# A change to a kernel

A Trainium2 kernel in Tile for eight cores. Each change is traced through the code before it is run; then its result is given, and at the end why.

## The inputs

From the reference program:

~~~python
kernel_name = 'mk_macaron_d1_jaxref_r4_137a34'
_drawn_inputs = setup_float32
def setup_float32(seed: int=0):
    np.random.seed(seed)
    _w = jnp.asarray
    def _L0_attn_setup():
        import jax, jax.numpy as jnp
        import numpy as np
        B, N, C = (4, 1370, 256)
        H, DH = (16, C // 16)
        N_ROPE = 1369
        def _rotate_half(x):
            x1, x2 = jnp.split(x, 2, axis=-1)
            return jnp.concatenate([-x2, x1], axis=-1)
        def _rope_apply(x, sin, cos):
            return x * cos + _rotate_half(x) * sin
        key = jax.random.key(0)
        ks = jax.random.split(key, 7)
        return {'x': jax.random.normal(ks[0], (B, N, C), dtype=jnp.float32), 'sin': jax.random.normal(ks[1], (N_ROPE, DH), dtype=jnp.float32), 'cos': jax.random.normal(ks[2], (N_ROPE, DH), dtype=jnp.float32), 'w_qkv': jax.random.normal(ks[3], (C, 3 * C), dtype=jnp.float32) * C ** (-0.5), 'b_qkv': jax.random.normal(ks[4], (3 * C,), dtype=jnp.float32) * 0.02, 'w_proj': jax.random.normal(ks[5], (C, C), dtype=jnp.float32) * C ** (-0.5), 'b_proj': jax.random.normal(ks[6], (C,), dtype=jnp.float32) * 0.02}
    _L0_attn_in = _L0_attn_setup()
    def _L0_ffn_setup():
        import jax, jax.numpy as jnp
        import numpy as np
        B, T, D, F_FF, E, TOP_K = (8, 512, 256, 1024, 8, 2)
        CAP_FACTOR = 1.25
        key = jax.random.key(0)
        ks = jax.random.split(key, 7)
        s = 0.02
        return {'x': jax.random.normal(ks[0], (B, T, D), dtype=jnp.float32), 'w_router': jax.random.normal(ks[1], (D, E), dtype=jnp.float32) * s, 'b_router': jnp.zeros((E,), dtype=jnp.float32), 'w1': jax.random.normal(ks[2], (E, D, F_FF), dtype=jnp.float32) * s, 'b1': jnp.zeros((E, F_FF), dtype=jnp.float32), 'w2': jax.random.normal(ks[3], (E, F_FF, D), dtype=jnp.float32) * s, 'b2': jnp.zeros((E, D), dtype=jnp.float32)}
    _L0_ffn_in = _L0_ffn_setup()
    _d = {'L0_attn_x': _L0_attn_in['x'], 'L0_attn_sin': _L0_attn_in['sin'], 'L0_attn_cos': _L0_attn_in['cos'], 'L0_attn_w_qkv': _L0_attn_in['w_qkv'], 'L0_attn_b_qkv': _L0_attn_in['b_qkv'], 'L0_attn_w_proj': _L0_attn_in['w_proj'], 'L0_attn_b_proj': _L0_attn_in['b_proj'], 'L0_ffn_w_router': _L0_ffn_in['w_router'], 'L0_ffn_b_router': _L0_ffn_in['b_router'], 'L0_ffn_w1': _L0_ffn_in['w1'], 'L0_ffn_b1': _L0_ffn_in['b1'], 'L0_ffn_w2': _L0_ffn_in['w2'], 'L0_ffn_b2': _L0_ffn_in['b2']}
    _x0 = _d['L0_attn_x']
    _d['L0_attn_x'] = jax.random.normal(jax.random.fold_in(jax.random.key(0), 1), (2, 2048, 256), dtype=_x0.dtype)
    del _x0
    return _d
def setup_float32(seed=0):
    import zlib
    import numpy as np
    out = dict(_drawn_inputs(seed))
    spreads = {'L0_ffn_b_router': (0.0, 0.1), 'L0_ffn_b1': (0.0, 0.318), 'L0_ffn_b2': (0.0, 0.1)}
    factors = {}
    for name, (base, spread) in spreads.items():
        noise = np.random.default_rng([zlib.crc32(name.encode()), seed]).standard_normal(out[name].shape)
        drawn = base * np.exp(spread * noise) if base else spread * noise
        out[name] = jnp.asarray(drawn.astype(out[name].dtype))
    for name, factor in factors.items():
        out[name] = (out[name] * factor).astype(out[name].dtype)
    return out
def setup_inputs():
    return {k: jnp.asarray(v).astype(jnp.bfloat16) for k, v in setup_float32(0).items()}
~~~

## The kernel

This version passes the check below.

~~~python
import numpy as np
import ml_dtypes
import concourse.bass as bass
from concourse import mybir
from concourse.kernels.custom_comms.mesh import tile_mesh_allgather_device, tile_mesh_alltoall_device
BF = mybir.dt.bfloat16
F32 = mybir.dt.float32
U32 = mybir.dt.uint32
ALU = mybir.AluOpType
ACTF = mybir.ActivationFunctionType
AX = mybir.AxisListType
GROUPS = [list(range(8))]
CAP = 640
def input_shard_spec():
    return {}
NS = 112
ENG_PE = mybir.EngineType.PE
def _consts():
    p = np.arange(128)
    ident = np.eye(128)
    ustrict = (p[:, None] < p[None, :]).astype(np.float32)
    ones = np.ones((128, 128))
    perm = ((p[:, None] == p[None, :] + 16) & (p[None, :] % 32 < 16)).astype(np.float32)
    return np.concatenate([ident, ustrict, ones, perm], axis=1).astype(ml_dtypes.bfloat16)
def kernel(tc, ins, outs):
    nc = tc.nc
    x, out = ins["L0_attn_x"][:], outs[0][:]
    V, A, P, T, SP = nc.vector, nc.scalar, nc.gpsimd, nc.tensor, nc.sync
    pid = nc.sync.partition_id()
    cb_d = nc.inline_tensor(_consts(), name="cbf")
    sm_d = nc.inline_tensor(np.tile(np.arange(8.0), (128, 4)).astype(np.float32), name="cio8")
    iota_d = nc.inline_tensor(np.repeat(np.arange(1.0, NS + 1), 8)[None, :].astype(ml_dtypes.bfloat16), name="ciota")
    pre_d = nc.inline_tensor(np.concatenate([np.ones((679, 16)), np.zeros((679, 16))], axis=1).astype(ml_dtypes.bfloat16), name="cpre")
    mk_d = nc.inline_tensor((np.arange(8)[None, :] < np.arange(8)[:, None]).astype(ml_dtypes.bfloat16), name="mkc")
    with (
        tc.sbuf_pool(name="w", bufs=1) as wp,
        tc.sbuf_pool(name="sb", bufs=1) as sb,
        tc.sbuf_pool(name="rot", bufs=2) as rp,
        tc.sbuf_pool(name="pp", bufs=4) as ppool,
        tc.psum_pool(name="big", bufs=3) as big,
        tc.psum_pool(name="acc", bufs=2) as accp,
        tc.tile_pool(name="dram", bufs=1, space=bass.MemoryType.DRAM) as dp,
        tc.manual_schedule(engines={ENG_PE, mybir.EngineType.SP}),
    ):
        def ps_big(dtype=F32):
            return big.tile([128, 1024], dtype, name="psb", tag="big")
        def ps_acc():
            return accp.tile([128, 512], F32, name="psa", tag="acc")
        xb = sb.tile([128, 4, 256], BF, name="xb")
        xv = x.rearrange("b n d -> (b n) d").rearrange("(i p c) d -> c p i d", c=8, p=128)
        SP.dma_start(out=xb[:], in_=xv[bass.ds(pid, 1)].squeeze(0))
        wrb = wp.tile([128, 2, 8], BF, name="wrb")
        A.dma_start(out=wrb[:], in_=ins["L0_ffn_w_router"][:].rearrange("(k p) e -> p k e", p=128))
        cb = wp.tile([128, 512], BF, name="cb")
        A.dma_start(out=cb[:], in_=cb_d[:, :])
        ident, ustrict, ones, perm = (cb[:, k * 128:(k + 1) * 128] for k in range(4))
        brt = wp.tile([128, 8], BF, name="brt")
        A.dma_start(out=brt[:], in_=ins["L0_ffn_b_router"][:].partition_broadcast(128))
        io8 = wp.tile([128, 32], F32, name="io8")
        A.dma_start(out=io8[:], in_=sm_d[:, :])
        iota8 = io8[:].rearrange("p (i e) -> p i e", e=8)
        maskc = wp.tile([128, 8], BF, name="maskc")
        SP.dma_start(out=maskc[:], in_=mk_d[bass.ds(pid, 1), :].squeeze(0).partition_broadcast(128))
        iotaE = wp.tile([128, NS, 8], BF, name="iotaE")
        SP.dma_start(out=iotaE[:].rearrange("p s e -> p (s e)"), in_=iota_d[0, :].partition_broadcast(128))
        w1all = wp.tile([128, 8, 2, 1024], BF, name="w1all")
        w2all = wp.tile([128, 8, 8, 256], BF, name="w2all")
        w1t = [w1all[:, e] for e in range(8)]
        w2t = [w2all[:, e] for e in range(8)]
        def load_expert(e, gate=None):
            d = SP.dma_start(out=w1t[e], in_=ins["L0_ffn_w1"][e].rearrange("(k p) f -> p k f", p=128))
            if gate is not None:
                tc.add_manual_dep(d.ins, gate.ins.name, mybir.DependencyInfo(mybir.DependencyClass.Sync, mybir.DependencyReason.DATA), reason="weights behind the choice exchange")
            SP.dma_start(out=w2t[e], in_=ins["L0_ffn_w2"][e].rearrange("(c p) d -> p c d", p=128))
        b1r = wp.tile([64, 128], BF, name="b1r")
        b2t = wp.tile([128, 8, 256], BF, name="b2t")
        wqkv = wp.tile([128, 2, 768], BF, name="wqkv")
        bqkv = wp.tile([1, 768], BF, name="bqkv")
        bpt = wp.tile([1, 256], BF, name="bpt")
        wpj = wp.tile([128, 4, 256], BF, name="wpj")
        csd = dp.tile([2048, 32], BF, name="csd")
        csn = wp.tile([128, 2, 32], BF, name="csn")
        SP.dma_start(out=b1r[:], in_=ins["L0_ffn_b1"][:].rearrange("e (c f) -> (e c) f", c=8))
        load_expert(0)
        SP.dma_start(out=b2t[:].rearrange("p e d -> p (e d)"), in_=ins["L0_ffn_b2"][:].rearrange("e d -> (e d)").partition_broadcast(128))
        def qkv_loads():
            SP.dma_start(out=wqkv[:], in_=ins["L0_attn_w_qkv"][:].rearrange("(k p) f -> p k f", p=128))
            SP.dma_start(out=bqkv[:], in_=ins["L0_attn_b_qkv"][:].unsqueeze(0))
            SP.dma_start(out=csd[0:679, :], in_=pre_d[:, :])
            SP.dma_start(out=csd[679:2048, 0:16], in_=ins["L0_attn_cos"][:, :])
            SP.dma_start(out=csd[679:2048, 16:32], in_=ins["L0_attn_sin"][:, :])
        def late_loads(gate):
            for e in range(1, 8):
                load_expert(e, gate)
                gate = None
                if e == 3:
                    qkv_loads()
            csv = csd[:, :].rearrange("(u p c) s -> c p u s", p=128, c=8)
            SP.dma_start(out=csn[:], in_=csv[bass.ds(pid, 1)].squeeze(0))
            SP.dma_start(out=bpt[:], in_=ins["L0_attn_b_proj"][:].unsqueeze(0))
            wpv = ins["L0_attn_w_proj"][:].rearrange("(g h d) c -> h d g c", g=4, h=4)
            for h in range(4):
                SP.dma_start(out=wpj[32 * h:32 * h + 16, :, :], in_=wpv[h])
        mhalf = wp.tile([128, 4], F32, name="mhalf")
        P.memset(mhalf[:], -0.5)
        P.memset(wpj[:], 0.0)
        v1all = sb.tile([128, 2, 8, 4, 32], BF, name="v1all")
        P.memset(v1all[:], 1.0)
        SS = sb.tile([128, 8192], BF, name="SS")
        S, Sw = (SS[:, o_:o_ + 4096].rearrange("p (i s e) -> p i s e", i=4, e=8) for o_ in (0, 4096))
        P.memset(Sw[:, :, NS:128, :], 0.0)
        def warm(n, src):
            w = ps_big()
            for _ in range(n):
                T.matmul(w[:, 0:512], lhsT=src[:, 0:128], rhs=src[:, 0:512], start=True, stop=True)
        pcs0 = ps_acc()
        for k in range(2):
            T.matmul(pcs0[:, 0:8], lhsT=ones, rhs=wrb[:, k, :], start=(k == 0), stop=(k == 1))
        wc = wp.tile([128, 2, 8], F32, name="wc")
        V.scalar_tensor_tensor(out=wc[:], in0=pcs0[:, 0:8].unsqueeze(1).to_broadcast([128, 2, 8]), scalar=-1.0 / 256, in1=wrb[:], op0=ALU.mult, op1=ALU.add)
        wch = wp.tile([128, 2, 8], BF, name="wch")
        V.tensor_copy(out=wch[:], in_=wc[:])
        wcl = wp.tile([128, 2, 8], BF, name="wcl")
        V.tensor_tensor(out=wcl[:], in0=wc[:], in1=wch[:], op=ALU.subtract)
        def stats(src, i, mv):
            st = rp.tile([128, 6], F32, name="st", tag="st")
            V.bn_stats(out=st[:], in_=src[:, i, :])
            V.bn_aggr(out=mv[:, i, :], in_=st[:])
        def rstd(mv, rs, sl):
            n = len(range(*sl.indices(4)))
            P.tensor_scalar(out=rs[:, sl], in0=mv[:, sl, 1], scalar1=1e-5, scalar2=None, op0=ALU.add)
            P.tensor_tensor(out=rs[:, sl], in0=rs[:, sl], in1=mhalf[:, 0:n], op=ALU.pow)
        class St:
            pass
        def alloc_state(nm):
            s = St()
            for n_, sh, dt_ in (("mv", [128, 4, 2], F32), ("rs", [128, 4], F32), ("lg", [128, 4, 8], F32), ("mx", [128, 4, 8], F32), ("ix", [128, 4, 8], U32),
                                ("ixf", [128, 4, 2], F32), ("m0", [128, 4, 8], BF), ("m1", [128, 4, 8], BF), ("mm", [128, 4, 8], BF),
                                ("gt", [128, 4, 8], F32), ("gs", [128, 4], F32), ("xn", [128, 4, 256], BF), ("lo", [128, 4, 256], BF), ("hi", [128, 4, 256], BF)):
                setattr(s, n_, sb.tile(sh, dt_, name=n_ + nm, tag=n_))
            return s
        def front(s, src, tl, split):
            n = len(tl)
            sl = slice(tl[0], tl[-1] + 1, tl[1] - tl[0])
            if split:
                for i in tl:
                    A.copy(out=s.hi[:, i, :], in_=src[:, i, :])
                    P.tensor_tensor(out=s.lo[:, i, :], in0=src[:, i, :], in1=s.hi[:, i, :], op=ALU.subtract)
                parts = [(s.hi, (wch, wcl)), (s.lo, (wch,))]
            else:
                parts = [(src, (wch, wcl))]
            xts = []
            for pi, (sx, ws_) in enumerate(parts):
                pt = ps_big(BF)
                for j, i in enumerate(tl):
                    for k in range(2):
                        T.transpose(out=pt[:, (j * 2 + k) * 128:(j * 2 + k + 1) * 128], in_=sx[:, i, k * 128:(k + 1) * 128], identity=ident)
                xt = sb.tile([128, n * 256], BF, name="xt", tag=f"xt{n}{pi}")
                h_ = n * 128
                A.copy(out=xt[:, 0:h_], in_=pt[:, 0:h_])
                A.copy(out=xt[:, h_:2 * h_], in_=pt[:, h_:2 * h_])
                xts.append(xt)
            for i in tl:
                stats(src, i, s.mv)
            rstd(s.mv, s.rs, sl)
            pl = ps_acc()
            for j in range(n):
                seq = [(xt, w_, k) for xt, (_, ws_) in zip(xts, parts) for w_ in ws_ for k in range(2)]
                for q, (xt, w_, k) in enumerate(seq):
                    T.matmul(pl[:, j * 8:(j + 1) * 8], lhsT=xt[:, (j * 2 + k) * 128:(j * 2 + k + 1) * 128], rhs=w_[:, k, :], start=(q == 0), stop=(q == len(seq) - 1))
            lg, mx, ix = s.lg, s.mx, s.ix
            sh = [128, n, 8]
            V.tensor_tensor(out=lg[:, sl, :], in0=pl[:, 0:8 * n].rearrange("p (i e) -> p i e", e=8), in1=s.rs[:, sl].unsqueeze(2).to_broadcast(sh), op=ALU.mult)
            V.tensor_tensor(out=lg[:, sl, :], in0=lg[:, sl, :], in1=brt[:].unsqueeze(1).to_broadcast(sh), op=ALU.add)
            for i in tl:
                V.max(out=mx[:, i, :], in_=lg[:, i, :])
                V.max_index(out=ix[:, i, :], in_max=mx[:, i, :], in_values=lg[:, i, :])
            V.tensor_copy(out=s.ixf[:, sl, :], in_=ix[:, sl, 0:2])
            V.tensor_tensor(out=s.m0[:, sl, :], in0=iota8[:, 0:n, :], in1=s.ixf[:, sl, 0:1].to_broadcast(sh), op=ALU.is_equal)
            V.tensor_tensor(out=s.m1[:, sl, :], in0=iota8[:, 0:n, :], in1=s.ixf[:, sl, 1:2].to_broadcast(sh), op=ALU.is_equal)
            V.tensor_tensor(out=s.mm[:, sl, :], in0=s.m0[:, sl, :], in1=s.m1[:, sl, :], op=ALU.add)
            return xts[0]
        def side(s, src, tl):
            n = len(tl)
            sl = slice(tl[0], tl[-1] + 1, tl[1] - tl[0])
            sh = [128, n, 8]
            for i in tl:
                V.tensor_scalar(out=s.xn[:, i, :], in0=src[:, i, :], scalar1=s.mv[:, i, 0:1], scalar2=s.rs[:, i:i + 1], op0=ALU.subtract, op1=ALU.mult)
            V.tensor_tensor(out=s.gt[:, sl, :], in0=s.lg[:, sl, :], in1=s.mx[:, sl, 0:1].to_broadcast(sh), op=ALU.subtract)
            A.activation(out=s.gt[:, sl, :], in_=s.gt[:, sl, :], func=ACTF.Exp)
            V.tensor_reduce(out=s.gs[:, sl], in_=s.gt[:, sl, :], axis=AX.X, op=ALU.add)
            V.reciprocal(out=s.gs[:, sl], in_=s.gs[:, sl])
            V.tensor_tensor(out=s.gt[:, sl, :], in0=s.gt[:, sl, :], in1=s.gs[:, sl].unsqueeze(2).to_broadcast(sh), op=ALU.mult)
        def build_s(key):
            for i in range(4):
                V.tensor_tensor(out=S[:, i, 0:NS], in0=iotaE[:], in1=key[:, i:i + 1, :].to_broadcast([128, NS, 8]), op=ALU.is_equal)
        ovf = [None]
        def flag_value(kmx):
            pf = ps_big(BF)
            T.transpose(out=pf[0:1, 0:128], in_=kmx[:], identity=ident)
            fl = sb.tile([1, 2], F32, name="fl", tag="fl")
            V.tensor_reduce(out=fl[:, 0:1], in_=pf[0:1, 0:128], axis=AX.X, op=ALU.max)
            V.tensor_scalar(out=fl[:, 1:2], in0=fl[:, 0:1], scalar1=NS + 0.5, scalar2=None, op0=ALU.is_gt)
            fi = sb.tile([1, 1], mybir.dt.int32, name="fi", tag="fi")
            V.tensor_copy(out=fi[:], in_=fl[:, 1:2])
            ovf[0] = nc.values_load(fi[0:1, 0:1], min_val=0, max_val=1)
        def experts(xn, wb, dst, src, hooks={}):
            bufT = sb.tile([128, 2, 8, NS], BF, name="bufT", tag="bufT")
            hs = NS // 2
            pbs = [ps_big(), ps_big()]
            for i in range(4):
                for k in range(2):
                    for hf in range(2):
                        T.matmul(pbs[k][:, hf * 512:hf * 512 + hs * 8], lhsT=xn[:, i, k * 128:(k + 1) * 128], rhs=S[:, i, hf * hs:(hf + 1) * hs, :].rearrange("p s e -> p (s e)"), start=(i == 0), stop=(i == 3))
            for k in range(2):
                for hf in range(2):
                    o_, i_ = bufT[:, k, :, hf * hs:(hf + 1) * hs].rearrange("p e s -> p s e"), pbs[k][:, hf * 512:hf * 512 + hs * 8].rearrange("p (s e) -> p s e", e=8)
                    if k == 0:
                        V.tensor_copy(out=o_, in_=i_)
                    else:
                        A.copy(out=o_, in_=i_)
            for i in range(4):
                (V if i < 2 else P).tensor_tensor(out=Sw[:, i, 0:NS], in0=S[:, i, 0:NS], in1=wb[:, i:i + 1, :].to_broadcast([128, NS, 8]), op=ALU.mult)
            ST = sb.tile([128, 4, 8, 128], BF, name="ST", tag="ST")
            def st_build(i):
                pst = ps_big(BF)
                for e in range(8):
                    T.transpose(out=pst[:, e * 128:(e + 1) * 128], in_=Sw[:, i, :, e], identity=ident)
                if i % 2 == 0:
                    V.tensor_copy(out=ST[:NS, i], in_=pst[:NS].rearrange("p (e t) -> p e t", e=8))
                else:
                    A.copy(out=ST[:NS, i], in_=pst[:NS].rearrange("p (e t) -> p e t", e=8))
            hsb, gl = {}, {}
            def w1_stage(e):
                h = ps_big()
                hv = h[:].rearrange("p (c s) -> p c s", s=128)
                hsb[e] = rp.tile([128, 8, NS], F32, name="hsb", tag="hsb")
                gl[e] = rp.tile([128, 8, NS], BF, name="gl", tag="gl")
                for c in range(8):
                    for k in range(2):
                        T.matmul(hv[:, c, 0:NS], lhsT=w1t[e][:, k, c * 128:(c + 1) * 128], rhs=bufT[:, k, e, :], start=(k == 0), stop=(k == 1))
                for q in range(2):
                    V.tensor_tensor(out=hsb[e][:, 4 * q:4 * q + 4, :], in0=hv[:, 4 * q:4 * q + 4, 0:NS], in1=b1c[:, e * 8 + 4 * q:e * 8 + 4 * q + 4].unsqueeze(2).to_broadcast([128, 4, NS]), op=ALU.add)
                    last_gelu[0] = A.activation(out=gl[e][:, 4 * q:4 * q + 4, :], in_=hsb[e][:, 4 * q:4 * q + 4, :], func=ACTF.Gelu)
            w1_stage(0)
            w1_stage(1)
            st_build(0)
            st_build(1)
            st_build(2)
            st_build(3)
            y = [ps_acc(), ps_acc()]
            obs = {}
            def w2_stage(e):
                o = ps_big()
                for c in range(8):
                    T.matmul(o[:NS, 0:256], lhsT=gl[e][:, c, :], rhs=w2t[e][:, c, :], start=(c == 0), stop=(c == 7))
                obs[e] = rp.tile([128, 256], BF, name="ob", tag="ob")
                V.tensor_tensor(out=obs[e][:NS], in0=o[:NS, 0:256], in1=b2t[:NS, e, :], op=ALU.add)
            def comb(e):
                for i in (0, 2, 1, 3):
                    T.matmul(y[i % 2][:, (i // 2) * 256:(i // 2) * 256 + 256], lhsT=ST[:NS, i, e, :], rhs=obs[e][:NS], start=(e == 0 and i < 2), stop=(e == 7), skip_group_check=True)
            for e in range(8):
                if e >= 1 and e + 1 < 8:
                    w1_stage(e + 1)
                if e in hooks:
                    hooks[e]()
                w2_stage(e)
                if e:
                    comb(e - 1)
            comb(7)
            for hf in range(2):
                V.tensor_tensor(out=dst[:, hf::2, :], in0=src[:, hf::2, :], in1=y[hf][:].rearrange("p (i d) -> p i d", d=256), op=ALU.add)
        def one_expert(e, xn, keyf, wb, dst):
            ks = rp.tile([128, 4], BF, name="ks", tag="ks")
            V.tensor_copy(out=ks[:], in_=keyf[:, :, bass.ds(e, 1)].squeeze(2))
            kw_ = rp.tile([128, 4], BF, name="kw", tag="kw")
            V.tensor_copy(out=kw_[:], in_=wb[:, :, bass.ds(e, 1)].squeeze(2))
            w1s = SS[:, 1024:3072].rearrange("p (k f) -> p k f", k=2)
            V.tensor_copy(out=w1s, in_=w1all[:, bass.ds(e, 1)].squeeze(1))
            w2s = SS[:, 3072:5120].rearrange("p (c f) -> p c f", c=8)
            V.tensor_copy(out=w2s, in_=w2all[:, bass.ds(e, 1)].squeeze(1))
            b1s = sb.tile([128, 8], F32, name="b1s", tag="b1s")
            V.tensor_copy(out=b1s[:], in_=b1c[:].rearrange("p (e c) -> p e c", c=8)[:, bass.ds(e, 1)].squeeze(1))
            b2s = SS[:, 6912:7168]
            V.tensor_copy(out=b2s, in_=b2t[:, bass.ds(e, 1)].squeeze(1))
            Se = SS[:, 0:1024].rearrange("p (w i s) -> p w i s", w=2, i=4)
            V.memset(Se, 0.0)
            V.tensor_tensor(out=Se[:, 0, :, 0:NS], in0=iotaE[:, :, 0].unsqueeze(1).to_broadcast([128, 4, NS]), in1=ks[:].unsqueeze(2).to_broadcast([128, 4, NS]), op=ALU.is_equal)
            V.tensor_tensor(out=Se[:, 1, :, 0:NS], in0=Se[:, 0, :, 0:NS], in1=kw_[:].unsqueeze(2).to_broadcast([128, 4, NS]), op=ALU.mult)
            pb = ps_big()
            for k in range(2):
                for i in range(4):
                    T.matmul(pb[:, k * 512:k * 512 + 128], lhsT=xn[:, i, k * 128:(k + 1) * 128], rhs=Se[:, 0, i, :], start=(i == 0), stop=(i == 3))
            be = SS[:, 6656:6912].rearrange("p (k s) -> p k s", k=2)
            V.tensor_copy(out=be, in_=pb[:].rearrange("p (k s) -> p k s", k=2)[:, :, 0:128])
            pst = accp.tile([128, 1024], BF, name="psst", tag="acc")
            for i in range(4):
                T.transpose(out=pst[:, i * 128:(i + 1) * 128], in_=Se[:, 1, i, :], identity=ident)
            STe = SS[:, 6144:6656].rearrange("p (i t) -> p i t", i=4)
            V.tensor_copy(out=STe, in_=pst[:, 0:512].rearrange("p (i t) -> p i t", i=4))
            h = ps_big()
            hv = h[:].rearrange("p (c s) -> p c s", s=128)
            for c in range(8):
                for k in range(2):
                    T.matmul(hv[:, c, :], lhsT=w1s[:, k, c * 128:(c + 1) * 128], rhs=be[:, k, :], start=(k == 0), stop=(k == 1))
            ge = SS[:, 5120:6144].rearrange("p (c s) -> p c s", c=8)
            for c in range(8):
                A.activation(out=ge[:, c, :], in_=hv[:, c, :], func=ACTF.Gelu, bias=b1s[:, c:c + 1])
            o = ps_big()
            for c in range(8):
                T.matmul(o[:, 0:256], lhsT=ge[:, c, :], rhs=w2s[:, c, :], start=(c == 0), stop=(c == 7))
            oe = rp.tile([128, 256], BF, name="ob", tag="ob")
            V.tensor_tensor(out=oe[:], in0=o[:, 0:256], in1=b2s, op=ALU.add)
            for i in range(4):
                py = ps_acc()
                T.matmul(py[:, 0:256], lhsT=STe[:, i, :], rhs=oe[:], start=True, stop=True)
                V.tensor_tensor(out=dst[:, i, :], in0=dst[:, i, :], in1=py[:, 0:256], op=ALU.add)
        def ffn(s, src, dst, nm, last_tl, warm_src, after_recv=None, post=None, mid=lambda: None, **kw):
            mm, gt, gs, xn = s.mm, s.gt, s.gs, s.xn
            mall = sb.tile([128, 8, 32], BF, name="mall", tag="mall")
            tile_mesh_allgather_device(tc, mall[:], mm[:].rearrange("p i e -> p (i e)"), "R p f -> S p R f", replica_groups=GROUPS)
            side(s, src, last_tl)
            A.preload_act_table(ACTF.Gelu)
            rhs2 = sb.tile([128, 4, 16], BF, name="rhs2", tag="rhs2")
            V.tensor_copy(out=rhs2[:, :, 8:16], in_=mm[:])
            warm(14, warm_src)
            with nc.allow_low_precision(reason="small integer counts, exact in bf16"):
                gate = V.tensor_reduce(out=rhs2[:, :, 0:8], in_=mall[:].rearrange("p c (i e) -> p i e c", e=8), axis=AX.X, op=ALU.add)
            if after_recv:
                after_recv(gate)
            mym = sb.tile([128, 8, 32], BF, name="mym", tag="mym")
            P.tensor_tensor(out=mym[:], in0=mall[:], in1=maskc[:].unsqueeze(2).to_broadcast([128, 8, 32]), op=ALU.mult)
            pp = ps_acc()
            r2 = rhs2[:].rearrange("p i e -> p (i e)")
            T.matmul(pp[:, 0:64], lhsT=ustrict, rhs=r2, start=True, stop=False, skip_group_check=True)
            T.matmul(pp[:, 16:64], lhsT=ones, rhs=r2[:, 0:48], start=False, stop=False, skip_group_check=True)
            T.matmul(pp[:, 32:64], lhsT=ones, rhs=r2[:, 0:32], start=False, stop=False, skip_group_check=True)
            T.matmul(pp[:, 48:64], lhsT=ones, rhs=r2[:, 0:16], start=False, stop=False, skip_group_check=True)
            ppv = pp[:, 0:64].rearrange("p (i e) -> p i e", e=16)
            for c in range(8):
                T.matmul(ppv[:, :, 0:8], lhsT=ident, rhs=mym[:, c, :].rearrange("p (i e) -> p i e", e=8), start=False, stop=(c == 7), skip_group_check=True)
            warm(4, warm_src)
            kp = sb.tile([128, 4, 8], F32, name="kp", tag="kp")
            V.scalar_tensor_tensor(out=kp[:], in0=ppv[:, :, 0:8], scalar=CAP - 0.5, in1=mm[:], op0=ALU.is_lt, op1=ALU.mult)
            key = sb.tile([128, 4, 8], BF, name="key", tag="key")
            V.scalar_tensor_tensor(out=key[:], in0=ppv[:, :, 8:16], scalar=1.0, in1=kp[:], op0=ALU.add, op1=ALU.mult)
            keyf = sb.tile([128, 4, 8], F32, name="keyf", tag="keyf")
            build_s(key)
            V.scalar_tensor_tensor(out=keyf[:], in0=ppv[:, :, 8:16], scalar=1.0, in1=kp[:], op0=ALU.add, op1=ALU.mult)
            W = sb.tile([128, 4, 8], F32, name="W", tag="W")
            V.tensor_tensor(out=W[:], in0=gt[:], in1=kp[:], op=ALU.mult)
            V.tensor_reduce(out=gs[:], in_=W[:], axis=AX.X, op=ALU.add)
            V.tensor_scalar(out=gs[:], in0=gs[:], scalar1=1e-6, scalar2=None, op0=ALU.max)
            V.reciprocal(out=gs[:], in_=gs[:])
            wb = sb.tile([128, 4, 8], BF, name="wb", tag="wb")
            V.scalar_tensor_tensor(out=wb[:], in0=W[:], scalar=0.5, in1=gs[:].unsqueeze(2).to_broadcast([128, 4, 8]), op0=ALU.mult, op1=ALU.mult)
            def flag_part():
                kmx = sb.tile([128, 1], BF, name="kmx", tag="kmx")
                V.tensor_reduce(out=kmx[:], in_=key[:].rearrange("p i e -> p (i e)"), axis=AX.X, op=ALU.max)
                return kmx
            kmx = flag_part()
            experts(xn, wb, dst, src, hooks={0: lambda: flag_value(kmx), 7: mid}, **kw)
            with tc.If(ovf[0] != 0):
                with tc.For_i(0, 4):
                    V.tensor_scalar(out=keyf[:], in0=keyf[:], scalar1=float(-NS), scalar2=None, op0=ALU.add)
                    with tc.For_i(0, 8) as e:
                        one_expert(e, xn, keyf, wb, dst)
                P.memset(Sw[:, :, NS:128, :], 0.0)
            if post:
                post()
        last_gelu = [None]
        sa = alloc_state("a")
        x1 = sb.tile([128, 4, 256], F32, name="x1")
        xta = front(sa, xb, [0, 1, 2, 3], False)
        b1c = wp.tile([128, 64], F32, name="b1c")
        pb1 = ps_big(BF)
        T.transpose(out=pb1[:, 0:64], in_=b1r[:], identity=ident[0:64, 0:64])
        V.tensor_copy(out=b1c[:], in_=pb1[:, 0:64])
        wqk = wp.tile([128, 2, 4, 128], BF, name="wqk")
        wqr = wp.tile([128, 2, 4, 128], BF, name="wqr")
        bqk = wp.tile([1, 4, 128], BF, name="bqk")
        bqr = wp.tile([1, 4, 128], BF, name="bqr")
        csr = wp.tile([128, 2, 2, 8, 16], BF, name="csr")
        bcol = wp.tile([128, 8], F32, name="bcol")
        cst = wp.tile([128, 2, 256], BF, name="cst")
        def regroup(dst, dstr, src):
            for g in range(4):
                s = src.rearrange("p (q g h d) -> p g h q d", q=2, g=4, h=4)[:, g]
                d = dst[:, g].rearrange("p (h q d) -> p h q d", h=4, q=2)
                r = dstr[:, g].rearrange("p (h q d) -> p h q d", h=4, q=2)
                P.tensor_copy(out=d, in_=s)
                P.tensor_copy(out=r[:, :, :, 8:16], in_=s[:, :, :, 0:8])
                P.tensor_scalar(out=r[:, :, :, 0:8], in0=s[:, :, :, 8:16], scalar1=-1.0, scalar2=None, op0=ALU.mult)
        def qkv_prep_pool(gate):
            late_loads(gate)
            for k in range(2):
                regroup(wqk[:, k], wqr[:, k], wqkv[:, k, 0:512])
            regroup(bqk, bqr, bqkv[:, 0:512])
            P.tensor_copy(out=csr[:], in_=csn[:].rearrange("p u (s d) -> p u s d", s=2).unsqueeze(3).to_broadcast([128, 2, 2, 8, 16]))
        def qkv_prep_pe():
            pbias = ps_big()
            for g in range(4):
                T.matmul(pbias[:, g:g + 1], lhsT=bqk[0:1, g, :], rhs=ones[0:1, 0:1], start=True, stop=True)
                T.matmul(pbias[:, 4 + g:5 + g], lhsT=bqr[0:1, g, :], rhs=ones[0:1, 0:1], start=True, stop=True)
            for s_ in range(2):
                for u in range(2):
                    T.matmul(pbias[:, 512 + (s_ * 2 + u) * 128:512 + (s_ * 2 + u + 1) * 128], lhsT=csr[:, u, s_].rearrange("p a d -> p (a d)"), rhs=ident, start=True, stop=True)
            A.copy(out=bcol[:], in_=pbias[:, 0:8])
            A.copy(out=cst[:], in_=pbias[:, 512:1024].rearrange("p (s j) -> p s j", s=2))
        mv1 = sb.tile([128, 4, 2], F32, name="mv1")
        rs1 = sb.tile([128, 4], F32, name="rs1")
        xn1 = sb.tile([128, 4, 256], BF, name="xn1", tag="hi")
        xnT = sb.tile([128, 2, 2, 256], BF, name="xnT", tag="lo")
        snd, rcv, kz, v1 = [], [], [], []
        for u in range(2):
            snd.append(sb.tile([128, 8, 192], BF, name=f"snd{u}"))
            rcv.append(sb.tile([128, 8, 192], BF, name=f"rcv{u}"))
            kz.append(sb.tile([128, 8, 128], BF, name=f"kz{u}"))
            v1.append(v1all[:, u])
        def ln_stats(u):
            for i in (u, u + 2):
                stats(x1, i, mv1)
            rstd(mv1, rs1, slice(u, 4, 2))
        def ln_post():
            with tc.manual_schedule(engines={mybir.EngineType.DVE}):
                ln_stats(0)
                ln_stats(1)
                for i in (0, 2, 1, 3):
                    V.tensor_scalar(out=xn1[:, i, :], in0=x1[:, i, :], scalar1=mv1[:, i, 0:1], scalar2=rs1[:, i:i + 1], op0=ALU.subtract, op1=ALU.mult)
        def tr_pair(u):
            ptb = ps_big(BF)
            for b in range(2):
                for k in range(2):
                    T.transpose(out=ptb[:, k * 256 + b * 128:k * 256 + (b + 1) * 128], in_=xn1[:, 2 * b + u, k * 128:(k + 1) * 128], identity=ident)
            A.copy(out=xnT[:, u], in_=ptb[:, 0:512].rearrange("p (k t) -> p k t", k=2))
        def qkv_pair(u):
            for gp in range(2):
                pq = ps_big()
                for gg in range(2):
                    g = gp * 2 + gg
                    for w_, o_ in ((wqk, 0), (wqr, 256)):
                        for k in range(2):
                            T.matmul(pq[:, gg * 512 + o_:gg * 512 + o_ + 256], lhsT=w_[:, k, g, :], rhs=xnT[:, u, k, :], start=(k == 0), stop=(k == 1))
                qa = rp.tile([128, 2, 2, 128], BF, name="qa", tag="qa")
                qr = rp.tile([128, 2, 2, 128], BF, name="qr", tag="qr")
                pqv = pq[:].rearrange("p (g w b j) -> p g w b j", g=2, w=2, b=2)
                cv = [cst[:, w:w + 1, u * 128:(u + 1) * 128] for w in range(2)]
                for gg in range(2):
                    g = gp * 2 + gg
                    A.activation(out=qa[:, gg], in_=pqv[:, gg, 0], func=ACTF.Identity, bias=bcol[:, g:g + 1])
                    V.scalar_tensor_tensor(out=qr[:, gg], in0=pqv[:, gg, 1], scalar=bcol[:, 4 + g:5 + g], in1=cv[1].to_broadcast([128, 2, 128]), op0=ALU.add, op1=ALU.mult)
                V.tensor_tensor(out=qa[:].rearrange("p g b j -> p (g b) j"), in0=qa[:].rearrange("p g b j -> p (g b) j"), in1=cv[0].to_broadcast([128, 4, 128]), op=ALU.mult)
                V.tensor_tensor(out=snd[u][:].rearrange("p (b g) f -> p g b f", b=2)[:, gp * 2:gp * 2 + 2, :, 0:128], in0=qa[:], in1=qr[:], op=ALU.add)
                if gp == 0:
                    pv = ps_acc()
                    for b in range(2):
                        T.matmul(pv[:, b * 256:(b + 1) * 256], lhsT=ones[0:1, :], rhs=bqkv[0:1, 512:768], start=(b == 0), stop=False, skip_group_check=True)
                        for k in range(2):
                            T.matmul(pv[:, b * 256:(b + 1) * 256], lhsT=xnT[:, u, k, b * 128:(b + 1) * 128], rhs=wqkv[:, k, 512:768], start=False, stop=(k == 1), skip_group_check=True)
                    A.copy(out=snd[u][:].rearrange("p (b g) f -> p b g f", b=2)[:, :, :, 128:192], in_=pv[:].rearrange("p (b g d) -> p b g d", b=2, g=4))
            tile_mesh_alltoall_device(tc, rcv[u][:], snd[u][:], replica_groups=GROUPS)
            P.tensor_copy(out=v1[u][:, :, :, 0:16], in_=rcv[u][:, :, 128:192].rearrange("p r (a d) -> p r a d", d=16))
        def kz_pair(u):
            pk = ps_big()
            for q in range(2):
                T.matmul(pk[:, q * 512:(q + 1) * 512], lhsT=perm, rhs=rcv[u][:, q * 4:q * 4 + 4, 0:128], start=True, stop=True)
                (V.tensor_copy if u else A.copy)(out=kz[u][:, q * 4:q * 4 + 4, :], in_=pk[:, q * 512:(q + 1) * 512].rearrange("p (r j) -> p r j", r=4))
        ffn(sa, xb, x1, "a", [0, 1, 2, 3], xta, after_recv=qkv_prep_pool, post=ln_post, mid=qkv_prep_pe)
        pl_ = A.preload_act_table_set("natural_log_exp_and_others")
        tc.add_manual_dep(pl_.ins, last_gelu[0].ins.name, mybir.DependencyInfo(mybir.DependencyClass.Sync, mybir.DependencyReason.DATA), reason="table switch after the last gelu")
        warm(10, xta)
        tr_pair(0)
        warm(2, xta)
        qkv_pair(0)
        tr_pair(1)
        qkv_pair(1)
        with tc.high_priority(offset=200):
            kz_pair(0)
        ro = sb.tile([128, 8, 256], BF, name="ro")
        x2 = sb.tile([128, 4, 256], F32, name="x2")
        sc_ = alloc_state("c")
        oaccs = {}
        def qk_stage(qb, kt):
            u, r = kt // 8, kt % 8
            scs = [ps_big(), ps_big()]
            for h in range(4):
                T.matmul(scs[h // 2][:, (h % 2) * 512:(h % 2 + 1) * 512], lhsT=kz[u][32 * h:32 * h + 32, r, :],
                         rhs=rcv[qb // 2][32 * h:32 * h + 32, :, (qb % 2) * 64:(qb % 2 + 1) * 64], start=True, stop=True)
            pes = []
            for pr in range(2):
                pe = ppool.tile([128, 1024], BF, name="pe", tag="pe")
                A.activation(out=pe[:], in_=scs[pr][:], func=ACTF.Exp, scale=0.25)
                pes.append(pe)
            return pes
        def pv_stage(qb, kt, pes):
            u, r = kt // 8, kt % 8
            if kt == 0:
                oaccs[qb] = ps_acc()
            for h in range(4):
                T.matmul(oaccs[qb][32 * h:32 * h + 32, :], lhsT=v1[u][:, r, h, :], rhs=pes[h // 2][:, (h % 2) * 512:(h % 2 + 1) * 512],
                         start=(kt == 0), stop=(kt == 15), skip_group_check=True)
        def normalise(qb):
            os_ = rp.tile([128, 16, 32], F32, name="os", tag="os")
            V.transpose(out=os_[:].rearrange("p a b -> p (a b)"), in_=oaccs[qb][:])
            rd = rp.tile([128, 16], F32, name="rd", tag="rd")
            V.reciprocal(out=rd[:], in_=os_[:, :, 16])
            oq = rp.tile([128, 16, 32], BF, name="oq", tag="oq")
            V.tensor_tensor(out=oq[:], in0=os_[:], in1=rd[:].unsqueeze(2).to_broadcast([128, 16, 32]), op=ALU.mult)
            on = rp.tile([128, 8, 64], BF, name="on", tag="on")
            V.transpose(out=on[:].rearrange("p r j -> p (r j)"), in_=oq[:].rearrange("p a b -> p (a b)"))
            tile_mesh_alltoall_device(tc, ro[:, :, qb * 64:(qb + 1) * 64], on[:], replica_groups=GROUPS)
        def proj(u):
            for b in range(2):
                i = 2 * b + u
                pj = ps_acc()
                T.matmul(pj[:, 0:256], lhsT=ones[0:1, :], rhs=bpt[:], start=True, stop=False)
                for g in range(4):
                    T.matmul(pj[:, 0:256], lhsT=ro[:, b * 4 + g, u * 128:(u + 1) * 128], rhs=wpj[:, g, :], start=False, stop=(g == 3))
                V.tensor_tensor(out=x2[:, i, :], in0=x1[:, i, :], in1=pj[:, 0:256], op=ALU.add)
        steps = [(qb, kt) for qb in range(4) for kt in range(16)]
        prev = None
        for (qb, kt) in steps:
            pes = qk_stage(qb, kt)
            if prev is not None:
                pv_stage(*prev)
                if prev[1] == 15:
                    normalise(prev[0])
            if (qb, kt) == (0, 5):
                kz_pair(1)
            if (qb, kt) == (2, 8):
                proj(0)
            if (qb, kt) == (2, 11):
                xtc = front(sc_, x2, [0, 2], True)
                side(sc_, x2, [0, 2])
            prev = (qb, kt, pes)
        pv_stage(*prev)
        normalise(3)
        warm(7, xta)
        proj(1)
        warm(3, xta)
        xtd = front(sc_, x2, [1, 3], True)
        ob = sb.tile([128, 4, 256], BF, name="outb")
        ffn(sc_, x2, ob, "c", [1, 3], xta)
        oall = SS[:].rearrange("p (r f) -> p r f", r=8)
        ov = out.rearrange("b n d -> (b n) d").rearrange("(i p c) d -> i p c d", c=8, p=128)
        for i in range(4):
            tile_mesh_allgather_device(tc, oall[:, :, i * 256:(i + 1) * 256], ob[:, i, :], "R p f -> S p R f", replica_groups=GROUPS)
            (SP if i % 2 == 0 else A).dma_start(out=ov[i], in_=oall[:, :, i * 256:(i + 1) * 256])
~~~

## The check

Each version is built for the chip and then run in the instruction-level simulator with its race detector on. The run must end, and the outputs must be finite and agree with the reference within bounds. A version can fail by a data race, a semaphore race, a deadlock, NaN or inf, wrong values, a read of memory that it has not written, or a refusal by the build. The simulator fills memory that was never written with NaN and refuses most reads of bytes that still belong to an earlier tile. Tile gives a tile its slot at its first write; tiles of one tag take their slots in the order in which the code first writes them, while other ready work may be reordered; a deadlock over slots is found when the kernel is built.

## Change 1, to the kernel above

~~~diff
--- before.py
+++ after.py
@@ -14,6 +14,7 @@
 def input_shard_spec():
     return {}
 NS = 112
+SAFE = (75.0 * 4.0) ** 2
 ENG_PE = mybir.EngineType.PE
 def _consts():
     p = np.arange(128)
@@ -21,14 +22,18 @@
     ustrict = (p[:, None] < p[None, :]).astype(np.float32)
     ones = np.ones((128, 128))
     perm = ((p[:, None] == p[None, :] + 16) & (p[None, :] % 32 < 16)).astype(np.float32)
-    return np.concatenate([ident, ustrict, ones, perm], axis=1).astype(ml_dtypes.bfloat16)
+    bsel = np.zeros((128, 8))
+    for r in range(128):
+        bsel[r, (r // 32) + (0 if r % 32 < 16 else 4)] = 1.0
+    return np.concatenate([ident, ustrict, ones, perm, bsel], axis=1).astype(ml_dtypes.bfloat16)
 def kernel(tc, ins, outs):
     nc = tc.nc
     x, out = ins["L0_attn_x"][:], outs[0][:]
     V, A, P, T, SP = nc.vector, nc.scalar, nc.gpsimd, nc.tensor, nc.sync
     pid = nc.sync.partition_id()
     cb_d = nc.inline_tensor(_consts(), name="cbf")
-    sm_d = nc.inline_tensor(np.tile(np.arange(8.0), (128, 4)).astype(np.float32), name="cio8")
+    rows = np.arange(128) % 32
+    sm_d = nc.inline_tensor(np.concatenate([np.tile(np.arange(8.0), (128, 4)), np.eye(128)[:, 0:8], (rows < 16)[:, None], ((rows == 16) | (rows == 17))[:, None]], axis=1).astype(np.float32), name="cio8")
     iota_d = nc.inline_tensor(np.repeat(np.arange(1.0, NS + 1), 8)[None, :].astype(ml_dtypes.bfloat16), name="ciota")
     pre_d = nc.inline_tensor(np.concatenate([np.ones((679, 16)), np.zeros((679, 16))], axis=1).astype(ml_dtypes.bfloat16), name="cpre")
     mk_d = nc.inline_tensor((np.arange(8)[None, :] < np.arange(8)[:, None]).astype(ml_dtypes.bfloat16), name="mkc")
@@ -51,14 +56,16 @@
         SP.dma_start(out=xb[:], in_=xv[bass.ds(pid, 1)].squeeze(0))
         wrb = wp.tile([128, 2, 8], BF, name="wrb")
         A.dma_start(out=wrb[:], in_=ins["L0_ffn_w_router"][:].rearrange("(k p) e -> p k e", p=128))
-        cb = wp.tile([128, 512], BF, name="cb")
+        cb = wp.tile([128, 520], BF, name="cb")
         A.dma_start(out=cb[:], in_=cb_d[:, :])
         ident, ustrict, ones, perm = (cb[:, k * 128:(k + 1) * 128] for k in range(4))
+        bsel = cb[:, 512:520]
         brt = wp.tile([128, 8], BF, name="brt")
         A.dma_start(out=brt[:], in_=ins["L0_ffn_b_router"][:].partition_broadcast(128))
-        io8 = wp.tile([128, 32], F32, name="io8")
+        io8 = wp.tile([128, 42], F32, name="io8")
         A.dma_start(out=io8[:], in_=sm_d[:, :])
-        iota8 = io8[:].rearrange("p (i e) -> p i e", e=8)
+        iota8 = io8[:, 0:32].rearrange("p (i e) -> p i e", e=8)
+        id8f, qrows, mrows = io8[0:8, 32:40], io8[:, 40:41], io8[:, 41:42]
         maskc = wp.tile([128, 8], BF, name="maskc")
         SP.dma_start(out=maskc[:], in_=mk_d[bass.ds(pid, 1), :].squeeze(0).partition_broadcast(128))
         iotaE = wp.tile([128, NS, 8], BF, name="iotaE")
@@ -480,18 +487,93 @@
         x2 = sb.tile([128, 4, 256], F32, name="x2")
         sc_ = alloc_state("c")
         oaccs = {}
+        def qk_mm(scs, kcol, q):
+            for h in range(4):
+                T.matmul(scs[h // 2][:, (h % 2) * 512:(h % 2 + 1) * 512], lhsT=kcol[32 * h:32 * h + 32, :], rhs=q[32 * h:32 * h + 32], start=True, stop=True)
+        def queries(qb):
+            return rcv[qb // 2][:, :, (qb % 2) * 64:(qb % 2 + 1) * 64]
         def qk_stage(qb, kt):
-            u, r = kt // 8, kt % 8
             scs = [ps_big(), ps_big()]
-            for h in range(4):
-                T.matmul(scs[h // 2][:, (h % 2) * 512:(h % 2 + 1) * 512], lhsT=kz[u][32 * h:32 * h + 32, r, :],
-                         rhs=rcv[qb // 2][32 * h:32 * h + 32, :, (qb % 2) * 64:(qb % 2 + 1) * 64], start=True, stop=True)
+            qk_mm(scs, kz[kt // 8][:, kt % 8, :], queries(qb))
+            return scs
+        def exp_stage(scs):
             pes = []
             for pr in range(2):
                 pe = ppool.tile([128, 1024], BF, name="pe", tag="pe")
                 A.activation(out=pe[:], in_=scs[pr][:], func=ACTF.Exp, scale=0.25)
                 pes.append(pe)
             return pes
+        sq = SS[:, 0:2048].rearrange("p (u r j) -> p u r j", u=2, r=8)
+        nm = sb.tile([8, 5], F32, name="nm")
+        def norm_chunk(c):
+            pn = ps_acc()
+            T.matmul(pn[0:8, :], lhsT=bsel, rhs=sq[:, c // 2, (c % 2) * 4:(c % 2) * 4 + 4, :], start=True, stop=True)
+            V.tensor_reduce(out=nm[:, c:c + 1], in_=pn[0:8, :], axis=AX.X, op=ALU.max)
+        def norm_flag():
+            V.tensor_reduce(out=nm[:, 4:5], in_=nm[:, 0:4], axis=AX.X, op=ALU.max)
+            pn = ps_acc()
+            T.matmul(pn[0:1, 0:8], lhsT=nm[:, 4:5], rhs=id8f, start=True, stop=True)
+            nr = sb.tile([1, 14], F32, name="nr")
+            V.tensor_copy(out=nr[:, 0:8], in_=pn[0:1, 0:8])
+            V.tensor_tensor(out=nr[:, 8:12], in0=nr[:, 0:4], in1=nr[:, 4:8], op=ALU.mult)
+            V.tensor_reduce(out=nr[:, 12:13], in_=nr[:, 8:12], axis=AX.X, op=ALU.max)
+            V.tensor_scalar(out=nr[:, 13:14], in0=nr[:, 12:13], scalar1=SAFE, scalar2=None, op0=ALU.is_le)
+            ni = sb.tile([1, 1], mybir.dt.int32, name="ni")
+            V.tensor_copy(out=ni[:], in_=nr[:, 13:14])
+            return nc.values_load(ni[0:1, 0:1], min_val=0, max_val=1)
+        def true_max(scs_next):
+            pm, pa = ps_big(), ps_acc()
+            M = sb.tile([128, 2, 8, 4], F32, name="M")
+            with tc.For_i(0, 8) as r:
+                qs = rp.tile([128, 2, 128], BF, name="qs", tag="qs")
+                mt = rp.tile([128, 2, 4, 2], F32, name="mt", tag="mt")
+                for u in range(2):
+                    V.tensor_copy(out=qs[:, u], in_=rcv[u][:, bass.ds(r, 1), 0:128].squeeze(1))
+                for u in range(2):
+                    for h in range(4):
+                        for c in range(2):
+                            for q in range(2):
+                                T.matmul(pm[:, q * 512:(q + 1) * 512], lhsT=qs[32 * h:32 * h + 32, u, :], rhs=kz[c][32 * h:32 * h + 32, q * 4:q * 4 + 4, :], start=True, stop=True)
+                            V.tensor_reduce(out=mt[:, u, h, c:c + 1], in_=pm[:], axis=AX.X, op=ALU.max)
+                    V.tensor_tensor(out=M[:, u, bass.ds(r, 1), :].squeeze(1), in0=mt[:, u, :, 0], in1=mt[:, u, :, 1], op=ALU.max)
+            Mh = sb.tile([128, 2, 8, 4], BF, name="Mh")
+            Ml = sb.tile([128, 2, 8, 4], BF, name="Ml")
+            V.tensor_scalar(out=Mh[:], in0=M[:], scalar1=-1.0, scalar2=None, op0=ALU.mult)
+            V.scalar_tensor_tensor(out=Ml[:], in0=M[:], scalar=-1.0, in1=Mh[:], op0=ALU.mult, op1=ALU.subtract)
+            Mx = SS[:, 2048:4096].rearrange("p (u r h d) -> p u r h d", u=2, r=8, h=4)
+            V.memset(SS[:, 2048:4096], 0.0)
+            for u in range(2):
+                V.tensor_copy(out=Mx[:, u, :, :, 16], in_=Mh[:, u])
+                V.tensor_copy(out=Mx[:, u, :, :, 17], in_=Ml[:, u])
+            for u in range(2):
+                for hf in range(2):
+                    for q in range(4):
+                        T.matmul(pa[:, q * 128:(q + 1) * 128], lhsT=Mx[:, u, hf * 4 + q].rearrange("p h d -> p (h d)"), rhs=ident, start=True, stop=True)
+                    rv = rcv[u][:, hf * 4:hf * 4 + 4, 0:128]
+                    V.scalar_tensor_tensor(out=rv, in0=rv, scalar=qrows, in1=pa[:].rearrange("p (r j) -> p r j", r=4), op0=ALU.mult, op1=ALU.add)
+                V.tensor_scalar(out=kz[u][:], in0=kz[u][:], scalar1=mrows, scalar2=None, op0=ALU.add)
+            asb = rp.tile([128, 16, 32], F32, name="os", tag="os")
+            av = asb[:].rearrange("p a b -> p (a b)")
+            V.memset(av, 0.0)
+            with tc.For_i(0, 8) as r:
+                ks_ = rp.tile([128, 2, 128], BF, name="qs", tag="qs")
+                vs_ = rp.tile([128, 2, 4, 32], BF, name="vs", tag="vs")
+                for u in range(2):
+                    V.tensor_copy(out=ks_[:, u], in_=kz[u][:, bass.ds(r, 1), :].squeeze(1))
+                    V.tensor_copy(out=vs_[:, u], in_=v1[u][:, bass.ds(r, 1)].squeeze(1))
+                for u in range(2):
+                    for pr in range(2):
+                        pe = ppool.tile([128, 1024], BF, name="pe", tag="pe")
+                        for hh in range(2):
+                            h = pr * 2 + hh
+                            T.matmul(pm[:, hh * 512:(hh + 1) * 512], lhsT=ks_[32 * h:32 * h + 32, u, :], rhs=queries(0)[32 * h:32 * h + 32], start=True, stop=True)
+                        A.activation(out=pe[:], in_=pm[:], func=ACTF.Exp, scale=0.25)
+                        for hh in range(2):
+                            h = pr * 2 + hh
+                            T.matmul(pa[32 * h:32 * h + 32, :], lhsT=vs_[:, u, h, :], rhs=pe[:, hh * 512:(hh + 1) * 512], start=(u == 0), stop=(u == 1), skip_group_check=True)
+                V.tensor_tensor(out=av, in0=av, in1=pa[:], op=ALU.add)
+            V.tensor_copy(out=oaccs[0][:], in_=av)
+            qk_mm(scs_next, kz[0][:, 0, :], queries(1))
         def pv_stage(qb, kt, pes):
             u, r = kt // 8, kt % 8
             if kt == 0:
@@ -520,13 +602,27 @@
         steps = [(qb, kt) for qb in range(4) for kt in range(16)]
         prev = None
         for (qb, kt) in steps:
-            pes = qk_stage(qb, kt)
-            if prev is not None:
+            scs = qk_stage(qb, kt)
+            if (qb, kt) == (1, 0):
                 pv_stage(*prev)
-                if prev[1] == 15:
-                    normalise(prev[0])
+                with tc.If(safe == 0):
+                    true_max(scs)
+                pes = exp_stage(scs)
+                normalise(0)
+            else:
+                pes = exp_stage(scs)
+                if prev is not None:
+                    pv_stage(*prev)
+                    if prev[1] == 15:
+                        normalise(prev[0])
+            if qb == 0 and 8 <= kt < 12:
+                norm_chunk(kt - 8)
+            if (qb, kt) == (0, 13):
+                safe = norm_flag()
             if (qb, kt) == (0, 5):
                 kz_pair(1)
+                for u in range(2):
+                    P.tensor_tensor(out=sq[:, u], in0=rcv[u][:, :, 0:128], in1=rcv[u][:, :, 0:128], op=ALU.mult)
             if (qb, kt) == (2, 8):
                 proj(0)
             if (qb, kt) == (2, 11):
~~~

### Trace

1. Hunks in order.
 - `SAFE` = 300² = 90000.
 - `_consts` gains `bsel` [128,8], and `cio8` gains eight identity columns and two row masks (32+8+1+1 = 42).
 - `cb` becomes 520 wide, `io8` 42 wide; `iota8` is taken from columns 0:32; `id8f`, `qrows`, `mrows` are new views.
 - `qk_stage` is split into `qk_mm`, `queries`, `qk_stage`, `exp_stage`.
 - New `sq` in `SS[:, 0:2048]`, with `nm`, `norm_chunk`, `norm_flag` (tag `acc`, one fp32 matmul, a `values_load`).
 - New `true_max`: `pm` (tag `big`), `pa` (tag `acc`), `M`, `Mh`, `Ml`, tags `qs`, `mt`, `vs`, `os`, `pe`, and `Mx` in `SS[:, 2048:4096]`.
 - The step loop gets a special case at (1,0), norm chunks at (0,8..11), the flag at (0,13), squares at (0,5).

2. Constants. The `cb` and `io8` DMAs copy the full 520 and 42 columns, matching the inline tensors. `iota8` sees 32 columns as (4,8), as before. `id8f = io8[0:8, 32:40]` is rows 0..7 of `np.eye(128)[:, 0:8]`, the 8×8 identity. `bsel` row 0 goes to column 0 and row 16 to column 4; row 127 (block 3, 31 of 32) goes to column 7. `regroup` lays rows out as h·32 + q·16 + d, so columns 0..3 are query norms and 4..7 key norms. Every byte is loaded before it is read.

3. Does the square buffer overwrite something live? S and Sw are views of `SS`; S is columns 0..4095. After the first `ffn` its next use is `build_s` in the second, which rewrites S[:, i, 0:112]; the matmuls read only slots 0..111. `Mx` at 2048..4095 also stays within S, so the zeros of `Sw[:, :, NS:128, :]` (columns from 4096) survive. Tile orders the Pool writes behind earlier readers of `SS`. Closed.

4. Are the inputs of `sq` present? At (0,5) `kz_pair(1)` has already been written in code order, so `rcv[1]` comes from its exchange, and both u are squared: [128,8,128] each. Chunk 0 takes u=0, r 0..3; chunk 2 takes u=1, r 0..3; chunk 3 takes u=1, r 4..7. Each rhs is 4·128 = 512 columns, one bank. `pn[0:8, :]` is fully written, then reduced into `nm[:, c:c+1]`. Columns 0..3 are all filled by (0,11), before `norm_flag` at (0,13). Pool touches only SBUF.

5. Can the `acc` slots jam? There are two. `oaccs[0]` is first written at step (0,1) and holds one. Each `pn` uses the other and is freed by its DVE reduce or copy, which needs nothing later in PE order. At (1,0) `pa` takes the second slot and dies inside the block. `oaccs[1]` is written at step (1,1), when `pa` is released. Inside the block the two live tiles are `oaccs[0]` and `pa`: exactly two. No cycle.

6. Can the `big` slots jam? Three slots of two banks. At (1,0) `scs` takes two, after the exps of (0,15) release theirs; those exps precede in code and do not depend on the block. `pm` takes the third. `scs` stays live through the block until `exp_stage(scs)`. Nothing in `true_max` asks for a fourth. `pe` has four slots and each loop trip takes four; `pv_stage(*prev)` stands before the block, so the older pair is released there. Closed.

7. `norm_flag` legality. The matmul has fp32 [8,1] stationary and fp32 [8,8] moving operands, both from partition 0, output [1,8] in PSUM. The Trainium skill restricts fast weight load for fp32, not the matmul. `nr[:, 0:8]` is written by the copy, 8:12 is the product of query and key norms, 12 the maximum, 13 the comparison; each element is written before it is read. `ni` is int32, loaded with the same call form as `flag_value`. Every reduce is a max, so no low-precision sum is involved.

8. Which branch runs? Rotated components have variance near 2 over 16 dimensions, so squared norms average about 32, with tails on the order of 100 to 200. The product of the two maxima then probably lies below 90000. `safe` is probably 1 and the block is probably skipped. If skipped, does any later read depend on it? `oaccs[0]` is complete from `pv_stage`, `scs` was written by `qk_stage`, and `kz` and `rcv` are untouched. `exp_stage(scs)` and `normalise(0)` read what the old code read. The score times 0.25 is at most 75 when safe, and 2048·e^75 is about 8e35, finite in fp32.

9. The branch must be right as well, in case it runs. First loop, r=0: `qs[:, u]` copies the dynamic slice, so TensorE sees static addresses. For h=0, c=0, two matmuls fill both banks of `pm`, and DVE reduces 1024 columns into `mt[:, 0, 0, 0:1]`. At h=1 the row tile changes, but its write to `pm` waits for that reduce, so two row tiles never meet in one bank. Rows 16..31 of `kz` are zero, so the keys left in `qs` add nothing. After r=7, `M` is full: 2·8·4.

10. `Mh` + `Ml` represents −max in two bf16 parts. `Mx[:, u, r]` is [128 queries, 128 (h d)], and the matmul with `ident` gives rows 32h+16 and 32h+17. `rcv*qrows + pa` clears the old key rows and installs these; `kz` gains ones in rows 16, 17. The product is q·k − max for this and later query blocks. The old keys are dead: both `kz` tiles were built by (0,5). The instruction has one PSUM tensor input, and the scalar is [128,1] fp32.

11. Second loop, r=0, middle and 7: `pa` takes start at u=0 and stop at u=1 in four separate quadrants, so each first matmul clears only its own quadrant of the bank. DVE adds `pa` to `av`, which was memset earlier. Eight trips of two u cover sixteen key tiles. `oaccs[0]` then gets fp32 written by DVE, which is legal in PSUM. `qk_mm(scs_next, kz[0][:, 0, :], queries(1))` redoes (1,0) with the shifted operands, each h in its own bank.

12. Is a tile first written inside a loop and used after it a fault? `pm` and `M` are. Each has one static slot, and `M` is covered by all eight trips. How the builder books that slot is not settled by the printed lines, so it remains a build risk only.

13. Space. Growth is about 56 B of constants, 0.6 KiB for `M`, `Mh`, `Ml`, `nm`, `nr`, `ni`, and twice (512 + 64 + 512) B for `qs`, `mt`, `vs`: under 3 KiB. The printed tiles before it come to about 199400 B per partition, against about 208 KiB usable; the mesh helpers' own tiles are unseen. The sum is more than 5 KiB short of the limit.

14. Weighing. No fault on the ordinary path follows from the lines. The riskiest new access is the PSUM use inside the conditional, with `scs`, `pm`, `oaccs[0]` and `pa` filling all eight banks; `pm, pa = ps_big(), ps_acc()` closes it as exactly the last free slots. What remains is whether the builder accepts tiles first written inside the nested loop. The forecast is a pass.

Verdict before the run: it passes the check (chance of passing: 75 in 100).

### Result

The version passed the check.

## Why change 1 passed

A near version deadlocked:

~~~text
concourse.bass_interp.DeadlockException: Deadlock detected!
Tile psb_1369 (needed by I-1353, BassTileLoopBlock from kernel.py::526) is waiting for a slot of tag 'big' of pool 'big' (bufs=3); only 2 of that tag's slots are held (by psb_1341, psb_1342), but this control-flow block can't start until as many are free as its body uses.
If the tiles on a line above must be live at the same time, raise bufs= for their tag or give some of them another tag.
Core 0 deadlocked waiting for tile slot psb_1369 (space=PSUM, bytes=524288, tag=Some("big_big_109")) in instruction I-1353
[cut]
~~~

From that version to this one:

~~~diff
--- before.py
+++ after.py
@@ -523,4 +523,5 @@
             return nc.values_load(ni[0:1, 0:1], min_val=0, max_val=1)
         def true_max(scs_next):
+            pm, pa = ps_big(), ps_acc()
             M = sb.tile([128, 2, 8, 4], F32, name="M")
             with tc.For_i(0, 8) as r:
@@ -532,5 +533,4 @@
                     for h in range(4):
                         for c in range(2):
-                            pm = ps_big()
                             for q in range(2):
                                 T.matmul(pm[:, q * 512:(q + 1) * 512], lhsT=qs[32 * h:32 * h + 32, u, :], rhs=kz[c][32 * h:32 * h + 32, q * 4:q * 4 + 4, :], start=True, stop=True)
@@ -548,9 +548,8 @@
             for u in range(2):
                 for hf in range(2):
-                    pst = accp.tile([128, 1024], BF, name="psst", tag="acc")
                     for q in range(4):
-                        T.transpose(out=pst[:, q * 128:(q + 1) * 128], in_=Mx[:, u, hf * 4 + q].rearrange("p h d -> p (h d)"), identity=ident)
+                        T.matmul(pa[:, q * 128:(q + 1) * 128], lhsT=Mx[:, u, hf * 4 + q].rearrange("p h d -> p (h d)"), rhs=ident, start=True, stop=True)
                     rv = rcv[u][:, hf * 4:hf * 4 + 4, 0:128]
-                    V.scalar_tensor_tensor(out=rv, in0=rv, scalar=qrows, in1=pst[:, 0:512].rearrange("p (r j) -> p r j", r=4), op0=ALU.mult, op1=ALU.add)
+                    V.scalar_tensor_tensor(out=rv, in0=rv, scalar=qrows, in1=pa[:].rearrange("p (r j) -> p r j", r=4), op0=ALU.mult, op1=ALU.add)
                 V.tensor_scalar(out=kz[u][:], in0=kz[u][:], scalar1=mrows, scalar2=None, op0=ALU.add)
             asb = rp.tile([128, 16, 32], F32, name="os", tag="os")
@@ -563,13 +562,11 @@
                     V.tensor_copy(out=ks_[:, u], in_=kz[u][:, bass.ds(r, 1), :].squeeze(1))
                     V.tensor_copy(out=vs_[:, u], in_=v1[u][:, bass.ds(r, 1)].squeeze(1))
-                pa = ps_acc()
                 for u in range(2):
                     for pr in range(2):
-                        sc = ps_big()
                         pe = ppool.tile([128, 1024], BF, name="pe", tag="pe")
                         for hh in range(2):
                             h = pr * 2 + hh
-                            T.matmul(sc[:, hh * 512:(hh + 1) * 512], lhsT=ks_[32 * h:32 * h + 32, u, :], rhs=queries(0)[32 * h:32 * h + 32], start=True, stop=True)
-                        A.activation(out=pe[:], in_=sc[:], func=ACTF.Exp, scale=0.25)
+                            T.matmul(pm[:, hh * 512:(hh + 1) * 512], lhsT=ks_[32 * h:32 * h + 32, u, :], rhs=queries(0)[32 * h:32 * h + 32], start=True, stop=True)
+                        A.activation(out=pe[:], in_=pm[:], func=ACTF.Exp, scale=0.25)
                         for hh in range(2):
                             h = pr * 2 + hh
~~~

The tightest place is the PSUM slots inside `with tc.If(safe == 0): true_max(scs)`. Pool `big` has three slots, and `scs`, which `exp_stage(scs)` reads after the block, holds two. `pm, pa = ps_big(), ps_acc()` makes one `pm` serve both loops. Its first write is still inside the loops, but its life spans them, so the conditional needs a single `big` slot, the third. On the `acc` side `oaccs[0]` holds one slot and `pa` the other, reused for the query shift, the accumulation and nothing else.

The near version wrote `pm = ps_big()` in the body of `for c in range(2)` and `sc = ps_big()` per exponential. Its message says `psb_1369`, needed by a `BassTileLoopBlock`, waits though "only 2 of that tag's slots are held", because the block "can't start until as many are free as its body uses". The deciding rule comes from that message: a control-flow block can't start until as many of the tag's slots are free as its body uses, beyond those that tiles it uses already hold. By the line numbers of the diff's first hunk, `kernel.py::526` is the first loop's `with tc.For_i(0, 8) as r:`. Its body, with a new tile each trip of the unrolled Python loops, asked for more than the one free slot; the count it asked for is not printed.

The hoisted tiles cost overlap only: each rewrite of `pm` waits for its reduce or exponential.

On a chip. No chip run of this version is shown, and a pass in the simulator leaves that open.

The trace in hindsight. The forecast was right. Steps 5, 6 and 14 decided it, by counting `scs`, `pm`, `oaccs[0]` and `pa` against three and two slots; they did not know that a block reserves its body's slots first, which the near version's message shows. Step 10 holds: `qrows` is zero in rows 16 to 31 of each block of 32, so the old keys there are cleared, and `pa` then fills rows 16 and 17, the two rows in which `mrows` puts ones.

The result settles step 12's doubt about tiles first written in a loop, and step 13's space. Step 8 guessed the branch from estimated norms, and step 13 rested on unseen helper tiles. The shifted path's values are not shown by any printed run.

To carry over. When tiles are allocated inside a Tile loop or conditional, count the slots its whole body uses against those still held by tiles that outlive the block. A tile shared across the body can bring that count down to what is free.
